# A change to a kernel

A Trainium2 kernel in raw Bass. Each change is traced through the code before it is run; then its result is given, and at the end why.

## The inputs

From the reference program:

~~~python
kernel_name = 'mk_hybrid_d1_jaxref_r8_0b7c15'
~~~

The reference program's inputs, by name, type and shape:

~~~text
L0_attn_a_hidden_states: float32 [8, 512, 128]
L0_attn_a_Wq: float32 [128, 1024]
L0_attn_a_Wk: float32 [128, 1024]
L0_attn_a_Wv: float32 [128, 1024]
L0_attn_a_Wo: float32 [1024, 128]
L0_attn_a_rel_bias_table: float32 [32, 16]
L0_attn_b_Wq: float32 [128, 128]
L0_attn_b_bq: float32 [128]
L0_attn_b_Wk: float32 [128, 128]
L0_attn_b_bk: float32 [128]
L0_attn_b_Wv: float32 [128, 128]
L0_attn_b_bv: float32 [128]
L0_attn_b_dist_emb: float32 [255, 8]
L0_attn_b_Wo: float32 [128, 128]
L0_attn_b_bo: float32 [128]
L0_attn_b_ln_gamma: float32 [128]
L0_attn_b_ln_beta: float32 [128]
L0_ffn_wqkv: float32 [2, 128, 1536]
L0_ffn_q_scale: float32 [2, 64]
L0_ffn_k_scale: float32 [2, 64]
L0_ffn_wo: float32 [2, 512, 128]
L0_ffn_ln_g: float32 [2, 128]
L0_ffn_ln_b: float32 [2, 128]
L0_ffn_w1: float32 [2, 128, 682]
L0_ffn_b1: float32 [2, 682]
L0_ffn_w2: float32 [2, 341, 128]
L0_ffn_b2: float32 [2, 128]
~~~

## The kernel

This version passes the check below. Parts that the changes do not touch are left out, as marked.

~~~python
from contextlib import ExitStack
import numpy as np
import concourse.bass as bass
from concourse import mybir
ALU = mybir.AluOpType
ACT = mybir.ActivationFunctionType
AX = mybir.AxisListType
F32 = mybir.dt.float32
I32 = mybir.dt.int32
P = 128
BATCH, SEQ, DIM = 8, 512, 128
LT = SEQ // P
NT = BATCH * LT
BIG = 3.0e38
HA, DK = 16, 64
PAIRS_A = HA // 2
UNITS_A = BATCH * PAIRS_A
BUCKETS = 32
TABLE_W = SEQ + (LT - 1) * P
DIST_W = 2 * SEQ
HF, DF = 8, 64
INNER = HF * DF
PAIRS_F = HF // 2
WINDOW = 64
# ... lines 25 to 47 left out
def program(nc, arg):
# ... lines 49 to 52 left out
    def hold(eng, s, value):
        eng.wait_ge(s, value)
        eng.sem_inc(gate, 1)
# ... lines 56 to 58 left out
    def starting(name, n):
        s = sem(name)
        START[s] = n
        return s
# ... lines 63 to 97 left out
    def vector_ln(dve, k, kt=None, src=None, eps=LN_EPS):
# ... lines 99 to 102 left out
        with dve.Fori(0, BATCH // 2) as bb:
            for q in range(2):
# ... lines 105 to 114 left out
                nc.vector.tensor_scalar(ln_var[:, bass.ts(b, LT)], ln_mv[:, q, :, 1], eps, None,
                                        ALU.add).then_inc(ln_taken, 1)
                nc.vector.tensor_copy(ln_mean[:, bass.ts(b, LT)], ln_mv[:, q, :, 0]).then_inc(ln_taken, 1)
# ... lines 118 to 122 left out
        with dve.Fori(0, BATCH // 2) as bb:
            for q in range(2):
# ... lines 125 to 128 left out
                for j in range(LT):
                    t = b * LT + j
                    nc.vector.tensor_scalar(ln_rows[:, q, j, :], src[:, t, :], ln_mean[:, bass.ds(t, 1)],
                                            ln_rstd[:, bass.ds(t, 1)], ALU.subtract, ALU.mult).then_inc(ln_rows_done, 1)
    def pool_ln(pool, k):
        with pool.Fori(0, BATCH // 2) as bb:
            for q in range(2):
                i = bb * 2 + q + k * BATCH
                pool.wait_ge(ln_rows_done, i * LT + 3 * LT)
                nc.gpsimd.tensor_copy(y[:, bass.ts(bb * 2 + q, LT), :], ln_rows[:, q, :, :]).then_inc(ln_copied, 1)
# ... lines 139 to 147 left out
    def scalar_ln(act, kt, yT):
        with act.Fori(0, BATCH // 2) as bb:
            for q in range(2):
                ln_bank[q].wait_full(act, bb + kt * (BATCH // 2))
                nc.scalar.activation(yT[:, bass.ts(bb * 2 + q, SEQ)], ps[:, 6 + q, :],
# ... lines 153 to 199 left out
    def sync_attn_a_prep(sp):
# ... lines 201 to 206 left out
        for h in range(0, HA, 4):
            sp.dma_start(skew_bias[h:h + 4, :, :],
                         bass.AP(dist_bias.tensor, h * DIST_W, [[DIST_W, 4], [0, P], [1, DIST_W]])
                         ).then_inc(a_skew_stored, 16)
        sp.wait_ge(a_skew_stored, 16 * (HA // 4))
    def sync_attn_a(sp):
        with sp.Fori(0, UNITS_A // 2) as i:
            for q in range(2):
# ... lines 215 to 217 left out
                for n, w in enumerate(("L0_attn_a_Wq", "L0_attn_a_Wk", "L0_attn_a_Wv")):
                    sp.dma_start(a_wqkv[:, q, n, :], arg[w][:, bass.ts(pair, P)]).then_inc(a_loaded[q], 16)
                sp.dma_start(a_in[:, q, :], a_yT[:, bass.ts(u // PAIRS_A, SEQ)]).then_inc(a_loaded[q], 16)
                sp.wait_ge(a_biased, u * 8 + 8)
                sp.dma_start(a_table[:, q, :, :],
                             bass.AP(skew_bias.tensor, pair * (2 * P * DIST_W) + (P - 1),
# ... lines 224 to 235 left out
    def tensor_attn_a(pe):
# ... lines 237 to 257 left out
        def scores(u, par, lt):
# ... lines 259 to 262 left out
            for h in range(2):
                rows = slice(DK * h, DK * h + DK)
                nc.tensor.matmul(ps[:, h, :], a_qT[rows, par, lt * P:(lt + 1) * P], a_kT[rows, par, :],
# ... lines 266 to 378 left out
    def vector_attn_a(dve):
# ... lines 380 to 401 left out
        def add_to_x(u):
            dve.wait_ge(a_out_full, u + 1)
            dve.wait_ge(a_x_added, u + 2)
            rows = xs[:, bass.ts(u // PAIRS_A, LT), :].rearrange("p t d -> p (t d)")
            nc.vector.tensor_tensor(rows, rows, ps[:, QV_BANK, :], ALU.add).then_inc(a_x_added, 1)
# ... lines 407 to 427 left out
                    add_to_x(s - 2)
        move_k(0, 0)
        bias_and_min(0, 0, 0)
        bias_and_min(0, 0, 1)
        a_loop(dve, step)
        invert_sums(UNITS_A - 1, 1)
        move_out(UNITS_A - 2, 0)
        add_to_x(UNITS_A - 2)
        move_out(UNITS_A - 1, 1)
        add_to_x(UNITS_A - 1)
    def barrier(eng, n):
        eng.drain().then_inc(phase_done, 1)
        hold(eng, phase_done, n * 5)
    phase.close()
    f_wqkv = sb("f_wqkv", [P, DEPTH, 3 * INNER])
    f_wo = sb("f_wo", [P, DEPTH, PAIRS_F, DIM])
    f_w1 = sb("f_w1", [P, DEPTH, 2 * HID])
    f_w2 = sb("f_w2", [P, DEPTH, 3, DIM])
    f_ln = sb("f_ln", [P, DEPTH, 2])
    f_b1 = sb("f_b1", [P, DEPTH, 2, 3])
    f_b2 = sb("f_b2", [P, DEPTH, DIM])
    f_gain = sb("f_gain", [P, DEPTH, 2, DF])
    f_angle = sb("f_angle", [P, 2, LT, 2, DF])
    f_cs = sb("f_cs", [P, DEPTH, 2, LT, 2, DF])
    f_mask = sb("f_mask", [P, 2, P])
    f_power = sb("f_power", [P, 16])
    f_eps = sb("f_eps", [P, 16])
    f_xin = sb("f_xin", [P, LT, DIM])
    f_hT = sb("f_hT", [P, SEQ + 1])
    f_sq = sb("f_sq", [P, 2 * INNER])
    f_ss = sb("f_ss", [P, 2, 16])
    f_rn = sb("f_rn", [P, 16])
    f_rc = sb("f_rc", [P, 2 * INNER])
    f_rs = sb("f_rs", [P, 2 * INNER])
    f_rot = sb("f_rot", [P, 2 * INNER])
    f_qk = sb("f_qk", [P, 2 * INNER])
    f_qT = sb("f_qT", [P, PAIRS_F, P])
    f_kT = sb("f_kT", [P, PAIRS_F, WINDOW + SEQ])
    f_v = sb("f_v", [P, LT, INNER])
    f_vb = sb("f_vb", [P, LT, INNER])
    f_s = sb("f_s", [P, 2, HF, P])
    f_min = sb("f_min", [P, 2, HF])
    f_p = sb("f_p", [P, 2, HF, P])
    f_sum = sb("f_sum", [P, 2, HF])
    f_rsum = sb("f_rsum", [P, 2, HF])
    f_pT = sb("f_pT", [P, HF, P])
    f_oT = sb("f_oT", [P, SEQ])
    f_h = sb("f_h", [P, LT, DIM])
    f_st = sb("f_st", [P, LT, 6])
    f_mv = sb("f_mv", [P, LT, 2])
    f_lv = sb("f_lv", [P, LT])
    f_rstd = sb("f_rstd", [P, LT])
    f_hn = sb("f_hn", [P, LT, DIM])
    f_hnT = sb("f_hnT", [P, SEQ])
    f_gelu = sb("f_gelu", [P, 3, SEQ])
    f_hid = sb("f_hid", [P, 3, SEQ])
    def tile_sem(name, k=1):
        return starting(name, 4 * k)
    def batch_sem(name, k=1):
        return starting(name, 8 * k)
    def upto(g, k=1):
        return (g + 5) * k
    def upto_b(g, k=1):
        return (g + 9) * k
    f_const_loaded, f_w_loaded = sem("f_const_loaded"), sem("f_w_loaded")
    f_zeros, f_tabled = sem("f_zeros"), sem("f_tabled")
    F_LOADS = 17
    F_CONST = 4
    F_ZEROS = 6
    f_qk_full, f_squared, f_turned = tile_sem("f_qk_full", 2), tile_sem("f_squared", 2), tile_sem("f_turned", 6)
    f_summed, f_ss_ready, f_rn_ready = tile_sem("f_summed"), tile_sem("f_ss_ready"), tile_sem("f_rn_ready")
    f_rotated, f_normed = tile_sem("f_rotated"), tile_sem("f_normed")
    f_v_full, f_v_moved = tile_sem("f_v_full"), tile_sem("f_v_moved")
    f_vb_loaded = [starting(f"f_vb_loaded{n}", 32) for n in range(LT)]
    f_qT_full, f_kT_full = tile_sem("f_qT_full"), tile_sem("f_kT_full")
    f_qT_moved, f_kT_moved = tile_sem("f_qT_moved"), tile_sem("f_kT_moved")
    f_scored, f_masked, f_maxed = tile_sem("f_scored"), tile_sem("f_masked"), tile_sem("f_maxed")
    f_exped, f_inverted, f_p_ready = tile_sem("f_exped", HF), tile_sem("f_inverted"), tile_sem("f_p_ready")
    f_pT_full = [tile_sem("f_pT_full0"), tile_sem("f_pT_full1")]
    f_pT_moved = [tile_sem("f_pT_moved0"), tile_sem("f_pT_moved1")]
# ... lines 508 to 520 stand in the diff
            self.layer, self.first, self.m, self.par = at // BATCH, at == 0, m, m % 2
            self.batch = batch + call * BATCHES_F
            self.g = (batch + call * BATCHES_F) * LT + m
            self.t = (batch - self.layer * BATCH) * LT + m
    class Batch:
        def __init__(self, call, at, batch):
            self.layer = at // BATCH
            self.g = batch + call * BATCHES_F
            self.y = batch % BATCH
    def ffn_loop(eng, call, step):
        def body(at, batch):
            def rows(lag, m):
                back = (m - lag) // LT
                return Rows(call, at + back, batch + back, (m - lag) % LT) if 0 <= at + back < BATCHES_F else None
            def whole(back):
                return Batch(call, at + back, batch + back) if 0 <= at + back < BATCHES_F else None
            for m in range(LT):
                step(m, rows(0, m), rows(1, m), rows(2, m), rows(3, m), rows(4, m), whole(-1), whole(-2), whole(1))
        body(0, 0)
        body(1, 1)
        with eng.Fori(0, BATCH - 2) as i:
            body(2, i + 2)
        body(BATCH, BATCH)
        body(BATCH + 1, BATCH + 1)
        with eng.Fori(0, BATCH - 3) as i:
            body(BATCH + 2, i + (BATCH + 2))
        body(BATCHES_F - 1, BATCHES_F - 1)
        body(BATCHES_F, BATCHES_F)
        body(BATCHES_F + 1, BATCHES_F + 1)
    def sync_ffn(sp, call):
        done = f_const_loaded
        sp.dma_start(f_angle[:, 0, :, :, :], arg["rotary"][0]).then_inc(done, 16)
        sp.dma_start(f_angle[:, 1, :, :, :], arg["rotary"][1]).then_inc(done, 16)
        for w in range(2):
            half = slice(w * WINDOW, w * WINDOW + WINDOW)
            sp.dma_start(f_mask[half, :, :], arg["window_mask"][half, :, w * WINDOW:w * WINDOW + P]).then_inc(done, 16)
        done = f_w_loaded
        for l in range(DEPTH):
            sp.dma_start(f_wqkv[:, l, :], arg["L0_ffn_wqkv"][l]).then_inc(done, 16)
            for n, name in enumerate(("L0_ffn_q_scale", "L0_ffn_k_scale")):
                row = arg[name][l].unsqueeze(0)
                sp.dma_start(f_gain[:, l, n, :], row.broadcast_to([P, DF])).then_inc(done, 16)
            sp.dma_start(f_wo[:, l, :, :], arg["L0_ffn_wo"][l].rearrange("(c p) n -> p c n", p=P)).then_inc(done, 16)
            sp.dma_start(f_w1[:, l, :], arg["L0_ffn_w1"][l]).then_inc(done, 16)
            for c, (at, w) in enumerate(CHUNKS):
                sp.dma_start(f_w2[0:w, l, c, :], arg["L0_ffn_w2"][l, at:at + w, :]).then_inc(done, 16)
                for half in range(2):
                    sp.dma_start(f_b1[0:w, l, half, c:c + 1],
                                 arg["L0_ffn_b1"][l, half * HID + at:half * HID + at + w].unsqueeze(1)).then_inc(done, 16)
            sp.dma_start(f_ln[:, l, 0:1], arg["L0_ffn_ln_g"][l].unsqueeze(1)).then_inc(done, 16)
            sp.dma_start(f_ln[:, l, 1:2], arg["L0_ffn_ln_b"][l].unsqueeze(1)).then_inc(done, 16)
            sp.dma_start(f_b2[:, l, :], arg["L0_ffn_b2"][l].unsqueeze(0).broadcast_to([P, DIM])).then_inc(done, 16)
        sp.wait_ge(f_zeros, F_ZEROS * (call + 1))
        def step(m, a, b, s2, c, d, ln, mlp, nxt):
            if m == 3 and ln is not None:
# ... lines 576 to 584 stand in the diff
                sp.dma_start(f_vb[WINDOW:P, m, :], f_v[0:WINDOW, m, :]).then_inc(f_vb_loaded[m], 16)
                sp.dma_start(f_vb[0:WINDOW, (m + 1) % LT, :], f_v[WINDOW:P, m, :]).then_inc(f_vb_loaded[m], 16)
        ffn_loop(sp, call, step)
        for n in range(LT):
            sp.wait_ge(f_vb_loaded[n], 32 * ((call + 1) * BATCHES_F + 1))
    def pool_ffn(pool, call):
        tt = nc.gpsimd.tensor_tensor
        for n, buf in enumerate((f_hT[DIM // 2:P, 0:1], f_kT[:, :, 0:WINDOW], f_vb[:, :, :], f_h[0:1, 0, DIM // 2:DIM],
                                 f_power[:, :], f_eps[:, :])):
            nc.gpsimd.memset(buf, (0.0, 0.0, 0.0, 0.0, -0.5, L2_EPS)[n]).then_inc(f_zeros, 1)
            pool.wait_ge(f_zeros, F_ZEROS * call + n + 1)
        def fetch(x):
            hold(pool, f_xT_full, upto_b(x.g - 1))
            hold(pool, f_y_done, upto_b(x.g - BATCH))
            nc.gpsimd.tensor_copy(f_xin[:, :, :], y[:, bass.ts(x.y, LT), :]).then_inc(f_x_read, 1)
        fetch(Batch(call, 0, 0))
        pool.wait_ge(f_w_loaded, (call + 1) * (16 * F_LOADS * DEPTH))
        pool.wait_ge(f_const_loaded, 16 * F_CONST * (call + 1))
        for l in range(DEPTH):
            for h in range(2):
                to, swap = slice(h * 32, h * 32 + 32), slice((1 - h) * 32, (1 - h) * 32 + 32)
                for n, part in enumerate((to, swap)):
                    tt(f_cs[:, l, n, :, :, to], f_angle[:, n, :, :, to],
                       f_gain[:, l, :, part].unsqueeze(1).broadcast_to([P, LT, 2, 32]), ALU.mult).then_inc(f_tabled, 1)
        def step(m, a, b, s2, c, d, ln, mlp, nxt):
            if c is not None:
                pool.wait_ge(f_inverted, upto(c.g))
                tt(f_p[:, c.par, :, :], f_p[:, c.par, :, :],
                   f_rsum[:, c.par, :].unsqueeze(2).broadcast_to([P, HF, P]), ALU.mult).then_inc(f_p_ready, 1)
            if m == 0 and mlp is not None:
                pool.wait_ge(f_lv_ready, upto_b(mlp.g))
# ... lines 616 to 621 stand in the diff
            if m == 2 and nxt is not None:
                fetch(nxt)
            if a is not None:
                pool.wait_ge(f_turned, upto(a.g, 6))
                pool.wait_ge(f_normed, upto(a.g - 1))
                tt(f_rot[:, :], f_rc[:, :], f_rs[:, :], ALU.add).then_inc(f_rotated, 1)
                pool.wait_ge(f_ss_ready, upto(a.g))
                tt(f_rn[:, :], f_ss[:, 1, :], f_power[:, :], ALU.pow).then_inc(f_rn_ready, 1)
                pool.wait_ge(f_rn_ready, upto(a.g))
                pool.wait_ge(f_rotated, upto(a.g))
                pool.wait_ge(f_kT_full, upto(a.g - 1))
                tt(f_qk[:, :].rearrange("p (h d) -> p h d", d=DF), f_rot[:, :].rearrange("p (h d) -> p h d", d=DF),
                   f_rn[:, :].unsqueeze(2).broadcast_to([P, 16, DF]), ALU.mult).then_inc(f_normed, 1)
        ffn_loop(pool, call, step)
    def tensor_ffn(pe, call):
        mm, turn = nc.tensor.matmul, nc.tensor.transpose
        def turn_x(x):
            pe.wait_ge(f_x_read, upto_b(x.g))
            for j in range(LT):
                last = turn(ps[:, PROBS, j * P:(j + 1) * P], f_xin[:, j, :], ident[:, :])
            last.then_inc(f_xT_full, 1)
        def project_qk(a, b, s2, h):
            if a.m == 0:
                pe.wait_ge(f_hT_moved, upto_b(a.batch, 2))
            if b is not None and s2 is None:
                pe.wait_ge(f_squared, upto(b.g, 2))
                pe.wait_ge(f_turned, upto(b.g, 6))
            pe.wait_ge(f_qT_moved, upto(a.g - 2))
            pe.wait_ge(f_kT_moved, upto(a.g - 2))
            mm(ps[:, QK, :], h, f_wqkv[:, a.layer, 0:INNER], start=True, stop=True).then_inc(f_qk_full, 1)
            mm(ps[:, QK + 1, :], h, f_wqkv[:, a.layer, INNER:2 * INNER], start=True, stop=True).then_inc(f_qk_full, 1)
        def project_v(a, h):
            pe.wait_ge(f_v_moved, upto(a.g - 1))
            mm(ps[:, V_BANK, :], h, f_wqkv[:, a.layer, 2 * INNER:3 * INNER], start=True, stop=True).then_inc(f_v_full, 1)
        def transpose_probs(m, c, mlp):
            pe.wait_ge(f_p_ready, upto(c.g))
            if m == 2 and mlp is not None:
                pe.wait_ge(f_gelued, upto_b(mlp.g, 3))
            if m == 3 and mlp is not None:
                pe.wait_ge(f_hid_ready, upto_b(mlp.g, 3))
            for h in range(2):
                pe.wait_ge(f_pT_moved[h], upto(c.g - 1))
                for i in range(PAIRS_F):
                    last = turn(ps[:, PROBS + h, i * P:(i + 1) * P], f_p[:, c.par, PAIRS_F * h + i, :], ident[:, :])
                last.then_inc(f_pT_full[h], 1)
        def mix_values(c):
            pe.wait_ge(f_v_moved, upto(c.g))
            pe.wait_ge(f_vb_loaded[c.m], (c.batch + 2) * 32)
            pe.wait_ge(f_vb_loaded[(c.m - 1) % LT], (c.batch + (2 if c.m > 0 else 1)) * 32)
            pe.wait_ge(f_x_mid, upto(c.g - 1))
            pe.wait_ge(f_pT_moved[0], upto(c.g))
            pe.wait_ge(f_pT_moved[1], upto(c.g))
            for i in range(PAIRS_F):
                for w, vals in enumerate((f_vb, f_v)):
                    for h in range(2):
                        at = i * P + w * WINDOW
                        last = mm(ps[64 * h:64 * h + 64, MIXED, at:at + WINDOW],
                                  vals[:, c.m, (2 * i + h) * DF:(2 * i + h + 1) * DF],
                                  f_pT[:, PAIRS_F * h + i, w * WINDOW:(w + 1) * WINDOW], start=True, stop=True)
            last.then_inc(f_pv, 1)
        def transpose_qk(a, b):
            pe.wait_ge(f_normed, upto(b.g))
            for k, (full, moved) in enumerate(((f_qT_full, f_qT_moved), (f_kT_full, f_kT_moved))):
                if a is not None:
                    pe.wait_ge(f_squared, upto(a.g - 1, 2) + k + 1)
                    pe.wait_ge(f_turned, upto(a.g - 1, 6) + 3 * k + 3)
                else:
                    pe.wait_ge(moved, upto(b.g - 1))
                for i in range(PAIRS_F):
                    last = turn(ps[:, QK + k, i * P:(i + 1) * P], f_qk[:, k * INNER + i * P:k * INNER + (i + 1) * P],
                                ident[:, :])
                last.then_inc(full, 1)
        def join_heads(m, d, mlp):
            if m == 0 and mlp is not None:
                pe.wait_ge(f_y_done, upto_b(mlp.g - 1))
            if m == 1 and mlp is not None:
                pe.wait_ge(f_hnT_moved, upto_b(mlp.g))
            if m == 2 and mlp is not None:
                pe.wait_ge(f_gelued, upto_b(mlp.g, 3))
            if m == 3 and mlp is not None:
# ... lines 702 to 707 left out
        def mixed_free(c, d):
            if c is not None:
                pe.wait_ge(f_oT_moved, upto(c.g))
            elif d is not None:
                pe.wait_ge(f_x_mid, upto(d.g))
# ... lines 713 to 719 left out
        def mlp_up(mlp, half, full, chunks):
            for n in chunks:
                at, w = CHUNKS[n]
                mm(ps[0:w, PROBS + n, :], f_w1[:, mlp.layer, half * HID + at:half * HID + at + w], f_hnT[:, :],
# ... lines 724 to 731 left out
        def scores(b):
            pe.wait_ge(f_masked, upto(b.g - 1))
            pe.wait_ge(f_qT_moved, upto(b.g))
            hold(pe, f_kT_moved, upto(b.g))
            for i in range(PAIRS_F):
                for w in range(2):
                    for h in range(2):
                        rows = slice(64 * h, 64 * h + 64)
                        at = b.m * P + w * WINDOW
                        last = mm(ps[64 * w:64 * w + 64, SCORES + h, i * P:(i + 1) * P],
                                  f_qT[rows, i, w * WINDOW:(w + 1) * WINDOW], f_kT[rows, i, at:at + P],
                                  start=True, stop=True)
            last.then_inc(f_scored, 1)
        def step(m, a, b, s2, c, d, ln, mlp, nxt):
# ... lines 746 to 783 left out
    def scalar_ffn(act, call):
        def copy(out, src, done):
            nc.scalar.activation(out, src, ACT.Copy).then_inc(done, 1)
        def move_h(x):
            half = DIM // 2
            act.wait_ge(f_xT_full, upto_b(x.g))
            copy(f_hT[0:half, 0:SEQ], ps[0:half, PROBS, :], f_hT_moved)
            copy(f_hT[half:P, 1:SEQ + 1], ps[half:P, PROBS, :], f_hT_moved)
# ... lines 792 to 797 left out
                nc.scalar.activation(f_p[:, s2.par, n, :], f_s[:, s2.par, n, :], ACT.Exp, bias=f_min[:, s2.par, n:n + 1],
                                     scale=-1.0, accum_out=f_sum[:, s2.par, n:n + 1]).then_inc(f_exped, 1)
        def step(m, a, b, s2, c, d, ln, mlp, nxt):
            if a is not None:
                act.wait_ge(f_summed, upto(a.g - 1))
                for k in range(2):
                    act.wait_ge(f_qk_full, upto(a.g - 1, 2) + k + 1)
                    nc.scalar.activation(f_sq[:, k * INNER:(k + 1) * INNER], ps[:, QK + k, :],
                                         ACT.Square).then_inc(f_squared, 1)
            if a is not None:
                act.wait_ge(f_pv, upto(a.g - 4))
                act.wait_ge(f_vb_loaded[m], (a.batch + 1) * 32)
                act.wait_ge(f_v_full, upto(a.g))
                copy(f_v[:, m, :], ps[:, V_BANK, :], f_v_moved)
            if s2 is not None and m != 2:
                exps(s2, 0)
            if c is not None:
                act.wait_ge(f_pv, upto(c.g - 1))
                act.wait_ge(f_pT_full[1], upto(c.g))
                copy(f_pT[:, PAIRS_F:HF, :].rearrange("p i l -> p (i l)"), ps[:, PROBS + 1, :], f_pT_moved[1])
            if b is not None:
                act.wait_ge(f_scored, upto(b.g - 1))
                act.wait_ge(f_qT_full, upto(b.g))
                copy(f_qT[:, :, :].rearrange("p i l -> p (i l)"), ps[:, QK, :], f_qT_moved)
                act.wait_ge(f_kT_full, upto(b.g))
                copy(f_kT[:, :, WINDOW + b.m * P:WINDOW + (b.m + 1) * P],
                     ps[:, QK + 1, :].rearrange("p (i l) -> p i l", l=P), f_kT_moved)
            if s2 is not None and m == 2:
                exps(s2, 0)
            if c is not None:
                act.wait_ge(f_out_full, upto(c.g - 1))
                act.wait_ge(f_pv, upto(c.g))
                copy(f_oT[:, :], ps[:, MIXED, :], f_oT_moved)
            if s2 is not None:
                exps(s2, 1)
            if m == 0 and mlp is not None:
                act.wait_ge(f_value_full, upto_b(mlp.g - 1, 3))
                act.wait_ge(f_hnT_full, upto_b(mlp.g))
                nc.scalar.activation(f_hnT[:, :], ps[:, MIXED, :], ACT.Identity, bias=f_ln[:, mlp.layer, 1:2],
                                     scale=f_ln[:, mlp.layer, 0:1]).then_inc(f_hnT_moved, 1)
            if m == 1 and mlp is not None:
                act.wait_ge(f_hid_ready, upto_b(mlp.g - 1, 3))
                for n, (at, w) in enumerate(CHUNKS):
                    act.wait_ge(f_gate_full, upto_b(mlp.g - 1, 3) + (n + 1))
                    nc.scalar.activation(f_gelu[0:w, n, :], ps[0:w, PROBS + n, :], ACT.Gelu,
                                         bias=f_b1[0:w, mlp.layer, 1, n:n + 1]).then_inc(f_gelued, 1)
            if m == 3 and nxt is not None:
                act.wait_ge(f_v_full, upto(a.g))
                move_h(nxt)
        act.wait_ge(f_zeros, F_ZEROS * (call + 1))
        move_h(Batch(call, 0, 0))
        act.wait_ge(f_w_loaded, (call + 1) * (16 * F_LOADS * DEPTH))
        ffn_loop(act, call, step)
    def vector_ffn(dve, call):
        tt, ts, stt = nc.vector.tensor_tensor, nc.vector.tensor_scalar, nc.vector.scalar_tensor_tensor
        def mask_and_min(s2):
            dve.wait_ge(f_exped, upto(s2.g - 2, HF))
            dve.wait_ge(f_scored, upto(s2.g))
            tt(f_s[:, s2.par, :, :], ps[:, SCORES:SCORES + 2, :].rearrange("p b (i k) -> p (b i) k", k=P),
               f_mask[:, 1 if s2.m == 0 else 0, :].unsqueeze(1).broadcast_to([P, HF, P]), ALU.add).then_inc(f_masked, 1)
            dve.wait_ge(f_masked, upto(s2.g))
            nc.vector.tensor_reduce(f_min[:, s2.par, :], f_s[:, s2.par, :, :], AX.X, ALU.min).then_inc(f_maxed, 1)
        def turn_heads(a):
            cs = f_cs[:, a.layer, :, a.m, :, :]
            dve.wait_ge(f_rotated, upto(a.g - 1))
            for k in range(2):
                heads = ps[:, QK + k, :].rearrange("p (h d) -> p h d", d=DF)
                rc = f_rc[:, k * INNER:(k + 1) * INNER].rearrange("p (h d) -> p h d", d=DF)
                rs = f_rs[:, k * INNER:(k + 1) * INNER].rearrange("p (h d) -> p h d", d=DF)
                dve.wait_ge(f_squared, upto(a.g - 1, 2) + k + 1)
                tt(rc, heads, cs[:, 0, k, :].unsqueeze(1).broadcast_to([P, HF, DF]), ALU.mult).then_inc(f_turned, 1)
                for h in range(2):
                    to, src = slice(h * 32, h * 32 + 32), slice((1 - h) * 32, (1 - h) * 32 + 32)
                    tt(rs[:, :, to], heads[:, :, src],
                       cs[:, 1, k, to].unsqueeze(1).broadcast_to([P, HF, 32]), ALU.mult).then_inc(f_turned, 1)
        def sum_squares(a):
            dve.wait_ge(f_ss_ready, upto(a.g - 1))
            nc.vector.tensor_reduce(f_ss[:, 0, :], f_sq[:, :].rearrange("p (h d) -> p h d", d=DF), AX.X,
                                    ALU.add).then_inc(f_summed, 1)
            dve.wait_ge(f_rn_ready, upto(a.g - 1))
# ... lines 878 to 885 stand in the diff
            for j in range(LT):
                hold(dve, f_stats, upto_b(ln.g - 1, 2 * LT) + (j + 1))
                nc.vector.bn_aggr(f_mv[:, j, :], f_st[:, j, :]).then_inc(f_stats, 1)
            dve.wait_ge(f_rstd_ready, upto_b(ln.g - 1))
            dve.wait_ge(f_stats, upto_b(ln.g, 2 * LT))
            ts(f_lv[:, :], f_mv[:, :, 1], LN_EPS, None, ALU.add).then_inc(f_lv_ready, 1)
        def normalize(mlp):
            dve.wait_ge(f_hnT_full, upto_b(mlp.g - 1))
            dve.wait_ge(f_rstd_ready, upto_b(mlp.g))
            for j in range(LT):
                ts(f_hn[:, j, :], f_h[:, j, :], f_mv[:, j, 0:1], f_rstd[:, j:j + 1], ALU.subtract,
                   ALU.mult).then_inc(f_hn_ready, 1)
        def step(m, a, b, s2, c, d, ln, mlp, nxt):
            if s2 is not None:
                mask_and_min(s2)
            if a is not None:
                turn_heads(a)
            if c is not None:
                dve.wait_ge(f_pv, upto(c.g - 1))
                dve.wait_ge(f_pT_full[0], upto(c.g))
                nc.vector.tensor_copy(f_pT[:, 0:PAIRS_F, :].rearrange("p i l -> p (i l)"),
                                      ps[:, PROBS, :]).then_inc(f_pT_moved[0], 1)
            if d is not None:
                dve.wait_ge(f_out_full, upto(d.g))
                tt(y[:, d.t, :], y[:, d.t, :], ps[:, MIXED, 0:DIM], ALU.add).then_inc(f_x_mid, 1)
            if a is not None:
                sum_squares(a)
            if m == 0 and mlp is not None:
                normalize(mlp)
            if s2 is not None:
                dve.wait_ge(f_p_ready, upto(s2.g - 2))
                dve.wait_ge(f_exped, upto(s2.g, HF))
                nc.vector.reciprocal(f_rsum[:, s2.par, :], f_sum[:, s2.par, :]).then_inc(f_inverted, 1)
            if m == 3 and ln is not None:
                statistics(ln)
            if m == 2 and mlp is not None:
                dve.wait_ge(f_ff_full, upto_b(mlp.g - 1))
                dve.wait_ge(f_gelued, upto_b(mlp.g, 3))
                for n, (at, w) in enumerate(CHUNKS):
                    dve.wait_ge(f_value_full, upto_b(mlp.g - 1, 3) + (n + 1))
                    stt(f_hid[0:w, n, :], ps[0:w, PROBS + n, :], f_b1[0:w, mlp.layer, 0, n:n + 1], f_gelu[0:w, n, :],
                        ALU.add, ALU.mult).then_inc(f_hid_ready, 1)
            if m == 3 and mlp is not None:
                dve.wait_ge(f_y_biased, upto_b(mlp.g))
                dve.wait_ge(f_ff_full, upto_b(mlp.g))
                rows = y[:, bass.ts(mlp.y, LT), :].rearrange("p t d -> p (t d)")
                tt(rows, rows, ps[:, MIXED, :], ALU.add).then_inc(f_y_done, 1)
        dve.wait_ge(f_w_loaded, (call + 1) * (16 * F_LOADS * DEPTH))
        dve.wait_ge(f_zeros, F_ZEROS * (call + 1))
        dve.wait_ge(f_const_loaded, 16 * F_CONST * (call + 1))
        dve.wait_ge(f_tabled, (call + 1) * (4 * DEPTH))
        ffn_loop(dve, call, step)
    phase.close()
    QB = 4
    UNITS_B = BATCH * HB // QB
    STACK = 6 * DB
    WIN = SEQ + P
    EW = 2 * SEQ
    BF16 = mybir.dt.bfloat16
    split_dram = nc.dram_tensor("split_qk", [BATCH, 2, 3, P, SEQ], BF16).ap()
    stack_dram = nc.dram_tensor("stack_qk", [UNITS_B, 2, STACK, QB, SEQ], BF16).ap()
    rel_dram = [nc.dram_tensor("rel_q", [BATCH, LT, HB, P, WIN], F32).ap(),
                nc.dram_tensor("rel_k", [BATCH, LT, HB, P, WIN], F32).ap()]
    b_v_all = sb("b_v_all", [P, NT, DIM])
    b_wo = sb("b_wo", [P, HB // QB, DIM])
    b_e = sb("b_e", [STACK, 2, EW], BF16)
    b_sub = ExitStack()
    def sbs(name, shape, dt=F32):
        return b_sub.enter_context(nc.sbuf_tensor(name, shape, dt))
    b_yT = sbs("b_yT", [P, BATCH * SEQ])
    b_onehot = sbs("b_onehot", [P, 2, 2, EW])
    b_emb = sbs("b_emb", [P, 2, 6, DB])
    b_pick = sbs("b_pick", [STACK, 2, 3])
    b_e32 = sbs("b_e32", [STACK, 3, EW])
    b_es = sbs("b_es", [STACK, 3, EW], BF16)
    b_w = sbs("b_w", [P, 3, DIM])
    b_col = sbs("b_col", [P, 2])
    b_colq = sbs("b_colq", [P, 1])
    b_bv = sbs("b_bv", [P, DIM])
    b_bo = sbs("b_bo", [P, DIM])
# ... lines 966 to 999 left out
    def tensor_b_prep(pe):
        pe.wait_ge(b_const_loaded, 16 * B_CONST)
        for n in range(2):
            for half in range(2):
                for c in range(2):
                    last = nc.tensor.matmul(ps[0:STACK, 2 * n + half, :], b_emb[:, c, :, :].rearrange("p g c -> p (g c)"),
                                            b_onehot[:, n, c, half * 512:(half + 1) * 512], start=(c == 0), stop=(c == 1))
# ... lines 1007 to 1033 left out
    def sync_b0(sp):
        def load(b, q):
            hold(sp, b_v_moved, b + 1)
            sp.dma_start(b_in[:, q, :], b_yT[:, bass.ts(b, SEQ)]).then_inc(b_in_loaded[q], 16)
        def store(b, q):
            hold(sp, b_split, b * 3 + 9)
# ... lines 1040 to 1089 left out
    def vector_b0(dve):
        def step(b, q, i):
            dve.wait_ge(b_proj_full, b + 1)
            nc.vector.tensor_tensor(b_v_all[:, bass.ts(b, LT), :], ps[:, 4 * q + 2, :].rearrange("p (t d) -> p t d", t=LT),
# ... lines 1094 to 1112 left out
    def sync_b1_loads(pool):
        def step(u, q, i):
            hold(pool, b_st_stored[q], i * 32 + 32)
            hold(pool, b_rel_full[0], u * 16 + 16)
            hold(pool, b_rel_full[1], u * 16 + 16)
            for n in range(2):
                for g in range(6):
                    at = (n * 3 + SPLIT_ORDER[n][g]) * (P * SEQ)
                    src = bass.AP(split_dram.tensor, (u // QB) * (6 * P * SEQ) + (u % QB) * (QB * DB * SEQ) + at,
# ... lines 1122 to 1124 left out
    def sync_b1(sp):
        def step(u, q, i):
            hold(sp, b_st_loaded[q], i * 192 + 192)
            for n in range(2):
                sp.dma_start(stack_dram[u, n], b_st[n][:, q, :, :]).then_inc(b_st_stored[q], 16)
            for lt in range(LT):
                for n in range(2):
                    lo, hi = span(n, lt)
                    hold(sp, b_rel_moved[n], u * 16 + (lt * QB + QB + 2))
                    dst = bass.AP(rel_dram[n].tensor,
# ... lines 1135 to 1205 left out
    def pool_b2(pool):
# ... lines 1207 to 1210 left out
        def step(u, q, i):
            hold(pool, c_scored, u * TILES + 16)
            pool.dma_start(c_st[:, q, :, :, :].rearrange("p n h t -> p n (h t)"),
                           stack_dram[u].rearrange("n p h t -> p n (h t)")).then_inc(c_loaded[q], 16)
            for rt in range(LT):
                src = bass.AP(rel_dram[1].tensor, (u // QB) * (LT * HB * P * WIN) + (u % QB) * (QB * P * WIN)
                              + (rt * HB * P * WIN + P - 1), [[WIN - 1, P], [P * WIN, QB], [1, min(SEQ, P * (rt + 2))]])
                pool.dma_start(c_rk[:, q, rt, :, 0:min(SEQ, P * (rt + 2))], src).then_inc(c_loaded[q], 16)
            hold(pool, c_pv, u * LT + 4)
            for h in range(QB):
                nc.gpsimd.tensor_copy(c_v[:, q, :, h, 0:DB],
                                      b_v_all[:, bass.ts(u // QB, LT), bass.ds((u % QB) * (QB * DB) + h * DB, DB)]
                                      ).then_inc(c_v_ready, 1)
        unit_loop(pool, step)
    def sync_b2(sp):
        def step(u, q, i):
            for lt in range(LT):
                lo = P * max(0, lt - 1)
                hold(sp, c_biased, u * TILES + (QB * lt + 12))
                src = bass.AP(rel_dram[0].tensor, (u // QB) * (LT * HB * P * WIN) + (u % QB) * (QB * P * WIN)
# ... lines 1231 to 1336 left out
    def vector_b2(dve):
# ... lines 1338 to 1356 left out
        def add_to_y(u):
            dve.wait_ge(c_out_full, u + 1)
            dve.wait_ge(c_y_added, u + 1)
            rows = y[:, bass.ts(u // QB, LT), :].rearrange("p t d -> p (t d)")
            nc.vector.tensor_tensor(rows, rows, ps[:, 7, :], ALU.add).then_inc(c_y_added, 1)
# ... lines 1362 to 1389 left out
    def pool_b3(pool):
        pool.wait_ge(d_loaded, 32)
        def step(b, q, i):
            gain, shift = (d_gain[:, n, :].unsqueeze(1).broadcast_to([P, LT, DIM]) for n in range(2))
            rows = y[:, bass.ts(b, LT), :]
            hold(pool, ln_rows_done, b * LT + (3 * BATCH * LT + 3 * LT))
            nc.gpsimd.tensor_tensor(rows, ln_rows[:, q, :, :], gain, ALU.mult).then_inc(ln_copied, 1)
            hold(pool, ln_copied, b + (3 * BATCH + 3))
            nc.gpsimd.tensor_tensor(rows, rows, shift, ALU.add).then_inc(d_shifted, 1)
# ... lines 1399 to 1540 left out
def distance_onehot():
    d = np.arange(DIST_W) - (SEQ - 1)
    half, exact = BUCKETS // 2, BUCKETS // 4
    n = np.abs(d)
    large = exact + (np.log(np.maximum(n, 1).astype(np.float32) / np.float32(exact)) / np.float32(np.log(128 / exact))
                     * np.float32(half - exact)).astype(np.int32)
    bucket = (d > 0) * half + np.where(n < exact, n, np.minimum(large, half - 1))
    return (np.arange(BUCKETS)[:, None] == bucket[None, :]).astype(np.float32)
def rotary_tables():
    f = np.float32
    half = np.arange(0, DF, 2, dtype=f)
    inv = f(1.0) / f(10000.0) ** (half / f(DF))
    t = np.arange(SEQ, dtype=f)
    angle = t[:, None] * inv[None, :]
    base = (half + f(0.4 * DF)) / f(1.4 * DF)
# ... lines 1556 to 1595 left out
~~~

## The check

Each version is built for the chip and then run in the instruction-level simulator with its race detector on. The run must end, and the outputs must be finite and agree with the reference within bounds. A version can fail by a data race, a semaphore race, a deadlock, NaN or inf, wrong values, a read of memory that it has not written, or a refusal by the build. The simulator fills memory that was never written with NaN and refuses most reads of bytes that still belong to an earlier tile.

## Change 1, to the kernel above

~~~diff
--- before.py
+++ after.py
@@ -508,13 +508,14 @@
     f_pv, f_oT_moved, f_out_full, f_x_mid = (tile_sem("f_pv"), tile_sem("f_oT_moved"), tile_sem("f_out_full"),
                                              tile_sem("f_x_mid"))
     f_x_read, f_xT_full, f_hT_moved = batch_sem("f_x_read"), batch_sem("f_xT_full"), batch_sem("f_hT_moved", 2)
-    f_h_left, f_shift_loaded = batch_sem("f_h_left"), starting("f_shift_loaded", 32)
+    f_h_left, f_shift_loaded = batch_sem("f_h_left"), starting("f_shift_loaded", 48)
     f_stats, f_lv_ready, f_rstd_ready = batch_sem("f_stats", 2 * LT), batch_sem("f_lv_ready"), batch_sem("f_rstd_ready")
     f_hn_ready, f_hnT_full, f_hnT_moved = batch_sem("f_hn_ready", LT), batch_sem("f_hnT_full"), batch_sem("f_hnT_moved")
     f_gate_full, f_gelued, f_value_full, f_hid_ready = (batch_sem("f_gate_full", 3), batch_sem("f_gelued", 3),
                                                         batch_sem("f_value_full", 3), batch_sem("f_hid_ready", 3))
     f_ff_full, f_y_biased, f_y_done = batch_sem("f_ff_full"), batch_sem("f_y_biased"), batch_sem("f_y_done")
     QK, SCORES, PROBS, MIXED, V_BANK = 0, 2, 4, 6, 7
+    SHIFT = 112
     BATCHES_F = DEPTH * BATCH
     class Rows:
         def __init__(self, call, at, batch, m):
@@ -576,9 +577,10 @@
                 half = slice(DIM // 2, DIM)
                 hold(sp, f_x_mid, upto(d.g))
                 hold(sp, f_hn_ready, upto_b(ln.g - 1, LT))
-                rows = y[:, bass.ts(ln.y, LT), :]
-                sp.dma_start(f_h[1:P, :, :], rows[0:P - 1, :, :]).then_inc(f_shift_loaded, 16)
-                sp.dma_start(f_h[0:1, 1:LT, half], rows[P - 1:P, 0:LT - 1, half]).then_inc(f_shift_loaded, 16)
+                rows = y[:, bass.ts(ln.y, LT), half]
+                sp.dma_start(f_h[1:SHIFT + 1, :, half], rows[0:SHIFT, :, :]).then_inc(f_shift_loaded, 16)
+                sp.dma_start(f_h[SHIFT + 1:P, :, half], rows[SHIFT:P - 1, :, :]).then_inc(f_shift_loaded, 16)
+                sp.dma_start(f_h[0:1, 1:LT, half], rows[P - 1:P, 0:LT - 1, :]).then_inc(f_shift_loaded, 16)
             if a is not None:
                 hold(sp, f_v_moved, upto(a.g))
                 hold(sp, f_pv, upto(a.g - 3))
@@ -616,6 +618,7 @@
                 pool.wait_ge(f_hn_ready, upto_b(mlp.g - 1, LT))
                 tt(f_rstd[:, :], f_lv[:, :], f_power[:, 0:LT], ALU.pow).then_inc(f_rstd_ready, 1)
             if m == 1 and mlp is not None:
+                hold(pool, f_shift_loaded, 48 * (mlp.g + 2))
                 hold(pool, f_h_left, upto_b(mlp.g))
                 rows = y[:, bass.ts(mlp.y, LT), :]
                 tt(rows, rows, f_b2[:, mlp.layer, :].unsqueeze(1).broadcast_to([P, LT, DIM]), ALU.add).then_inc(f_y_biased, 1)
@@ -878,8 +881,8 @@
             dve.wait_ge(f_summed, upto(a.g))
             tt(f_ss[:, 1, :], f_ss[:, 0, :], f_eps[:, :], ALU.max).then_inc(f_ss_ready, 1)
         def statistics(ln):
-            hold(dve, f_shift_loaded, 32 * (ln.g + 2))
             nc.vector.tensor_copy(f_h[:, :, 0:DIM // 2], y[:, bass.ts(ln.y, LT), 0:DIM // 2]).then_inc(f_h_left, 1)
+            hold(dve, f_shift_loaded, 48 * (ln.g + 2))
             dve.wait_ge(f_h_left, upto_b(ln.g))
             for j in range(LT):
                 nc.vector.bn_stats(f_st[:, j, :], f_h[:, j, :]).then_inc(f_stats, 1)
~~~

### Trace

1. The diff, hunk by hunk.
 - f_shift_loaded starts at 48 instead of 32, and the constant SHIFT = 112 is added.
 - sync_ffn: the shift of y into f_h becomes three DMAs, all on columns 64:128. They cover partitions 1..112, partitions 113..127, and partition 0 for tiles 1..3. The old first DMA carried all 128 columns.
 - pool_ffn, m == 1: a hold on f_shift_loaded at 48*(mlp.g + 2) is added before the f_b2 add into y.
 - vector_ffn, statistics: the tensor_copy of the left half of y into f_h now stands before the hold on f_shift_loaded, whose value becomes 48*(ln.g + 2).

2. Are the counts right? Three DMAs give 48 per batch on a start of 48. Batch 0 ends at 96 = 48*2, batch 7 at 432 = 48*9, batch 15 at 816 = 48*17. With call > 0, g carries on from 16*call, so the same rule holds. Both waits ask for the full total of their batch. The Trainium skill's DMA page says only the full increment means that the data landed, and that intermediate counts from two DMAs in flight may mix. Here the wait needs all three DMAs, and the next batch's DMAs are held by f_hn_ready for ln.g - 1, which follows that wait on DVE. The counts close.

3. Are the slices right? f_h[1:113] has 112 partitions and rows[0:112] has 112. f_h[113:128] has 15 and rows[112:127] has 15. Partition 0 takes rows[127:128] for tiles 0..2 into tiles 1..3. f_h[0:1, 0, 64:128] is the pool memset's zero. The right half is fully written. The left half is written on all 128 partitions by the copy. Every access is SBUF to SBUF, legal for SP and DVE, and dim 0 carries the partitions.

4. Do the copy and the DMAs collide now that they may overlap? The copy writes columns 0:64 of f_h and the DMAs write 64:128. Both only read y. The bytes are disjoint, so the narrower DMAs make the early copy possible as far as f_h goes.

5. Does the pool add into y run over the shift's reads? f_h_left used to fire after the shift had landed; now it may fire before. The new line `hold(pool, f_shift_loaded, 48 * (mlp.g + 2))` stands before `tt(rows, rows, f_b2...)`, and f_h_left still covers the copy's read. In body(17), mlp = 15 asks for 816, reached by the DMAs of body(16). Can increments for batch g+1 arrive before the pool's wait for g? Those DMAs need f_x_mid of that batch's last tile. Its f_p_ready comes from the pool at m == 2 of the same body, after the pool's m == 1. This closes.

6. Does the copy overwrite left-half bytes of f_h that normalize of the previous batch still reads? In a middle body, say at = 5, normalize(mlp = 3) runs at m == 0 and statistics(ln = 4) at m == 3. At m == 2 DVE waits on f_gelued for mlp 3. That follows f_gate_full, whose up-projection reads f_hnT, written by scalar after f_hnT_full. The PE lines that wait on f_hn_ready are left out, but DVE work lies between as well: at m == 1 and m == 2 later operations were completed and waited on (`f_masked`, `f_summed`). In the tail, body(16), the f_gelued wait at m == 2 still stands. No fault is found here.

7. What orders the copy after the writes of y that it reads? Formerly SP held f_x_mid at upto(d.g), issued the DMAs, and DVE waited for their completion, so the last y add was known complete before the copy. At m == 3, d = rows(4, 3): (3-4)//4 = -1 and tile 3, so d is the last tile of ln. The writer is `tt(y[:, d.t, :], y[:, d.t, :], ps[:, MIXED, 0:DIM], ALU.add).then_inc(f_x_mid, 1)` on DVE, in the very step that calls statistics(ln).

8. In a body where a exists, e.g. at = 1 or at = 5, sum_squares(a) stands between them. It issues a tensor_reduce after the y add and waits `f_summed` at upto(a.g) before the max. VectorE is a strict FIFO, so a later instruction has been seen complete. The add is plausibly ordered before the copy there.

9. The tail: body(16) has at = 16 with BATCHES_F = 16. rows() returns None unless at + back < 16. At m == 3: a has back 0, None. b is (3-1)//4 = 0, None. s2 is (3-2)//4 = 0, None. c is (3-3)//4 = 0, None. d has back -1, batch 15, tile 3. ln = whole(-1) = batch 15, mlp = batch 14.

10. DVE's instructions in that step, up to statistics, are then: wait f_out_full, the y add on y[:, 31, :], nothing from sum_squares, nothing from the reciprocal, then statistics(15). Its first line is now `nc.vector.tensor_copy(f_h[:, :, 0:DIM // 2], y[:, bass.ts(ln.y, LT), 0:DIM // 2])` with ln.y = 7, tiles 28..31. Tile 31 is written by the immediately preceding DVE instruction, and no wait stands between. The f_shift_loaded hold, which carried f_x_mid back through SP, now comes after the copy.

11. Does program order on VectorE excuse it? The skill's VectorE page says the DRAIN does not make a same-engine read-after-write safe: a tensor_copy of the tail of a tile just written read stale columns when no semaphore or other DVE op stood between. The printed code treats such pairs the same way, for example the wait on f_masked between the mask add and the min. So this pair is unordered.

12. Weighing: counts, slices, the pool hold and the disjoint halves hold up. The one fault is the copy of y ahead of any wait on f_x_mid in body(16), m == 3; it depends on no schedule, since nothing separates the two instructions. The forecast is that the detector reports write and read of y on DVE as a data race, before any value comparison.

Verdict before the run: it fails with a data race (chance of passing: 8 in 100).

### Result

The version failed with a data race.

~~~text
RaceCondition: Single-core race (core 0)
READ(y) without proper synchronization with prior op WRITE(y) which is DVE instruction #2881, but this READ is only synchronized with DVE instructions through #2880.
Prior Instruction I-16673 : DVE TensorTensor wait:S[f_out_full]>=68 out=[dt.float32@y_set+3968:[[4096, 128], [1, 128]]] in=[dt.float32@y_set+3968:[[4096, 128], [1, 128]], dt.float32@ps_set+3072:[[4096, 128], [1, 128]]] op=AluOpType.add  update:S[f_x_mid]++1
Current Instruction I-16674 : DVE TensorCopy out=[dt.float32@f_h_set:[[512, 128], [128, 4], [1, 64]]] in=[dt.float32@y_set+3584:[[4096, 128], [128, 4], [1, 64]]]  update:S[f_h_left]++1
~~~

## Trying a fix

Step 10 found it. Write #2881 is the y add in body(16): `f_out_full` >= 68 gives d.g = 63, and offset 3968 is tile 31. The left-half copy's range starts at 3584, tile 28. `statistics(ln)` needs a completed `f_x_mid` count of 68 before it.

~~~diff
--- before.py
+++ after.py
@@ -921,4 +921,5 @@
                 nc.vector.reciprocal(f_rsum[:, s2.par, :], f_sum[:, s2.par, :]).then_inc(f_inverted, 1)
             if m == 3 and ln is not None:
+                dve.wait_ge(f_x_mid, upto(d.g))
                 statistics(ln)
             if m == 2 and mlp is not None:
~~~

At m == 3, d is the last tile of ln, so the wait asks for exactly the add just issued: start 4 plus 64 increments is 68. Its increment precedes the wait on the same queue, so no deadlock follows. The completed add also stands after the normalize reads of f_h's left half. The early copy and the right-half DMAs stay. The remaining risk is a second fault in left-out lines, which looks small. Chance of passing: 88 in 100.

The patched version passed the check.

The pass confirms that a wait on `f_x_mid` before `statistics(ln)` closes the reported pair, and no second fault showed in the simulator; the patched version was not run on a chip. The patch cures the fault: it waits for the add that the copy needs and not for the DMAs. It gives up only the copy's start before that add completes. The narrowed DMAs, the early copy and the pool hold stay.

## Why change 1 failed

The deciding rule, in the message and on the Trainium skill's VectorE page, is that DVE program order does not make a read after a write safe. Before the change the `f_shift_loaded` hold protected the copy: SP had held `f_x_mid` before issuing the DMAs, so their completion carried the add's completion to DVE. Actual harm on a chip is not run and unclear: the page measured stale data in the writer's last columns, while this copy reads columns 0:64 of tile 31 and reads other tiles too.

The trace in hindsight. The forecast was right, and by the real cause. Steps 9 and 10 decided it, by running the tail where `a` is None and finding the add and the copy adjacent; step 11 supplied the rule. The result also fits step 8's "plausibly ordered": the report came in the tail, after bodies with `a` present had run without one. The patched version's pass says nothing on that step, since its wait stands before every call of `statistics`. That pass agrees with steps 2 to 5 on the 48-counts, slices, disjoint halves and pool hold, as far as the simulator can show. Step 6 leaned partly on PE lines left out; in the patched version the wait on the latest y add also follows the earlier `normalize` in the DVE queue.

To carry over. When a wait moves behind a VectorE read, list every producer it covered through other engines, and run the pipeline's drain iterations, where skipped stages can leave the writer and the reader adjacent.
